# A change to a kernel

A Trainium2 kernel in raw Bass. Each change is traced through the code before it is run; then its result is given, and at the end why.

## The inputs

From the reference program:

~~~python
kernel_name = 'mk_adaln_d1_jaxref_r8_19fe72'
~~~

The reference program's inputs, by name, type and shape:

~~~text
L0_attn_x: float32 [8, 512, 256]
L0_attn_Wq: float32 [2048, 256]
L0_attn_Wk: float32 [512, 256]
L0_attn_Wv: float32 [512, 256]
L0_attn_Wo: float32 [256, 2048]
L0_ffn_gate_w: float32 [15, 256]
L0_ffn_w1: float32 [15, 176, 256]
L0_ffn_w2: float32 [15, 256, 176]
L0_ffn_w3: float32 [15, 176, 256]
L0_ffn_sw1: float32 [176, 256]
L0_ffn_sw2: float32 [256, 176]
L0_ffn_sw3: float32 [176, 256]
L0_c: float32 [8, 256]
L0_wmod: float32 [256, 1536]
~~~

## The kernel

This version passes the check below. Parts that the changes do not touch are left out, as marked.

~~~python
import math
from contextlib import ExitStack
import concourse.bass as bass
from concourse import mybir
def adaln_moe_kernel(nc, x, c_t, wmod, wqkv_t, wo_t, gate_t, w13_t, w2_t, rope, tabc, tokc, out):
    fp32, f16, bf16, u32 = mybir.dt.float32, mybir.dt.float16, mybir.dt.bfloat16, mybir.dt.uint32
    ALU, ACT, AX = mybir.AluOpType, mybir.ActivationFunctionType, mybir.AxisListType
    B, S, D = x.shape
    TT = S // 128
    KK = D // 128
    HD = 128
    NKV = 4
    NH = 16
    GRP = NH // NKV
    NQK = NKV + NH
    NPROJ = (NQK + NKV) * HD
    VAT = NQK * HD
    E = gate_t.shape[1]
    NE = E + 1
    INTER = 176
    HI = INTER // 2
    T = B * S
    W = D + 4
    REG = T + 128
    SH0 = E * REG
    NSH = T // 128
    PAD0 = SH0 + T
    FAR = 1 << 20
    NRT = NT_ROUTED
    NT = NSH + NRT
    RSLOTS = 4
    STAGES = 4
    UNR = 8
    WSCALE = 16.0
    PSCALE = 1024.0
    SCALE = 1.0 / math.sqrt(HD)
    EPS = 1e-5
    NEG = -1e30
    P_AT = [0, 128, 384, 768]
    PT_AT = [0, 512, 1024, 896]
    PW = 1280
    ctx = ExitStack()
    with ctx:
        def sb(name, shape, dt, stack=ctx):
            return stack.enter_context(nc.sbuf_tensor(name, shape, dt))
        def sem(name):
            return ctx.enter_context(nc.semaphore(name))
        xs = sb("xs", [128, B * TT, D], fp32)
# ... lines 49 to 53 left out
        p1 = ExitStack()
# ... lines 55 to 70 left out
        hT_hi = sb("hT_hi", [128, KK, S], f16, p1)
        hT_lo = sb("hT_lo", [128, KK, S], f16, p1)
        gate_f = sb("gate_f", [128, KK, E], fp32, p1)
        gate_hi = sb("gate_hi", [128, KK, E], f16, p1)
        gate_lo = sb("gate_lo", [128, KK, E], f16, p1)
        xn = sb("xn", [128, TT, D], fp32, p1)
        hm_b = sb("hm_b", [128, TT, W], fp32, p1)
        rt2 = sb("rt2", [128, 2, S], fp32, p1)
        hc = rt2[:, :, :].rearrange("p a b -> p (a b)").rearrange("p (t d) -> p t d", d=D)
        rows_b = sb("rows_b", [128, 3, D], fp32, p1)
        ones = sb("ones", [128, 128], f16, p1)
        upper = sb("upper", [128, 128], f16, p1)
        maskb = sb("maskb", [128, 128], bf16, p1)
# ... lines 84 to 95 left out
        rep = sb("rep", [128, 2, TT, 24], fp32, p1)
        mx8 = sb("mx8", [128, 2, TT, 8], fp32, p1)
        hot = sb("hot", [128, 3, TT, E], fp32, p1)
        hot16 = sb("hot16", [128, TT, E], f16, p1)
        posa = sb("posa", [128, 3, TT, E], fp32, p1)
        posf = sb("posf", [128, 2, TT], fp32, p1)
        idxs = sb("idxs", [128, 2, TT], u32, p1)
        wtp = sb("wtp", [128, 2, TT], fp32, p1)
        lsum = sb("lsum", [128, 3, TT], fp32, p1)
        cT = sb("cT", [128, KK, B], fp32, p1)
        cE = sb("cE", [128, KK, B], fp32, p1)
        siluT = sb("siluT", [128, KK, B], fp32, p1)
        p1.close()
        p2 = ExitStack()
        stage = sb("stage", [128, STAGES, NE * INTER], fp32, p2)
        w13_hi = sb("w13_hi", [128, KK, NE * 2 * INTER], f16, p2)
        w2_hi = sb("w2_hi", [HI, 2, NE * D], f16, p2)
        w13_lo = sb("w13_lo", [128, KK, NE * 2 * INTER], f16, p2)
        w2_lo = sb("w2_lo", [HI, 2, NE * D], f16, p2)
        xt = sb("xt", [128, UNR, W], fp32, p2)
        ys = sb("ys", [128, UNR, D], fp32, p2)
        tcnt = sb("tcnt", [128, 5, E], fp32, p2)
        tcol = sb("tcol", [NRT, 6], fp32, p2)
        thot = sb("thot", [NRT, 2, E], fp32, p2)
        trow = sb("trow", [NRT, 128], fp32, p2)
        rowno = sb("rowno", [128, NRT], fp32, p2)
        tab_e = sb("tab_e", [1, NT], u32, p2)
        tab_r = sb("tab_r", [1, NT], u32, p2)
        runu = sb("runu", [1, NE], u32, p2)
        zrow = sb("zrow", [128, W], fp32, p2)
        xT_hi = sb("xT_hi", [128, 2, KK, 128], f16, p2)
# ... lines 127 to 130 left out
        gain = sb("gain", [128, UNR], fp32, p2)
        hh = sb("hh", [128, 2, INTER], fp32, p2)
        aT_hi = sb("aT_hi", [HI, 2, 2, 128], f16, p2)
        aT_lo = sb("aT_lo", [HI, 2, 2, 128], f16, p2)
        p2.close()
        p3 = ExitStack()
        yk = sb("yk", [128, 2, 3, TT, D], fp32, p3)
        gbr = sb("gbr", [128, 2, D], fp32, p3)
        yo = sb("yo", [128, 2, TT, D], fp32, p3)
        p3.close()
        wst = [pr[:, :, :].rearrange("p a b -> p (a b)")[:, 6 * D:6 * D + NPROJ], xs[:, TT:TT + NPROJ // D, :].rearrange("p a b -> p (a b)")]
        wo_st = qk_hi[:, 0:16, :].rearrange("p a b -> p (a b)").bitcast(fp32)
        wmod_st = qk_lo[:, 0:12, :].rearrange("p a b -> p (a b)").bitcast(fp32)
        mrow = pr[0:B, :, :].rearrange("p a b -> p (a b)")[:, 0:6 * D]
        mneg = v_hi[0:B, :, :].rearrange("p a b -> p (a b)").bitcast(fp32)[:, 0:D]
        mabs = v_lo[0:B, :, :].rearrange("p a b -> p (a b)").bitcast(fp32)[:, 0:D]
        mneg2 = v_hi[0:B, :, :].rearrange("p a b -> p (a b)").bitcast(fp32)[:, D:2 * D]
        mabs2 = v_lo[0:B, :, :].rearrange("p a b -> p (a b)").bitcast(fp32)[:, D:2 * D]
        ps = ctx.enter_context(nc.psum_tensor("ps", [128, 8, 512], fp32))
        mscr = nc.dram_tensor("mod_rows", (B, 6 * D), fp32, kind="Internal").ap()
        hd = nc.dram_tensor("expert_in", (NE * REG, W), fp32, kind="Internal").ap()
        yd = nc.dram_tensor("results", (3 * T, D), fp32, kind="Internal").ap()
        s_cmod = sem("s_cmod")
        s_x0, s_xr = sem("s_x0"), sem("s_xr")
        s_wq, s_wo, s_small = sem("s_wq"), sem("s_wo"), sem("s_small")
        s_const = sem("s_const")
        s_whi, s_wlo = sem("s_whi"), sem("s_wlo")
        s_cexp, s_silu, s_modmm, s_mod = sem("s_cexp"), sem("s_silu"), sem("s_modmm"), sem("s_mod")
# ... lines 159 to 179 left out
        s_scat, s_shst = sem("s_scat"), sem("s_shst")
# ... lines 181 to 185 left out
        s_ld = [sem(f"s_ld{r}") for r in range(UNR)]
        s_t1, s_t1hi, s_t1lo = sem("s_t1"), sem("s_t1hi"), sem("s_t1lo")
        s_up, s_sg, s_hh = sem("s_up"), sem("s_sg"), sem("s_hh")
        s_t2, s_t2hi, s_t2lo = sem("s_t2"), sem("s_t2hi"), sem("s_t2lo")
        s_dn = sem("s_dn")
        s_ev = sem("s_ev")
        s_st = [sem(f"s_st{r}") for r in range(UNR)]
        s_sel1 = sem("s_sel1")
        s_sel = sem("s_sel")
        s_home = [sem(f"s_home{r}") for r in range(UNR)]
        s_gat = sem("s_gat")
        s_sh = [sem("s_sh0"), sem("s_sh1")]
        s_c1, s_c2, s_c3, s_yo = sem("s_c1"), sem("s_c2"), sem("s_c3"), sem("s_yo")
        s_out = [sem("s_out0"), sem("s_out1")]
        SLOTS = 2
        QBANKS = 4
        PTB = 3
        HEAD0 = 6
        SPANS = ((0, NKV * HD, WSCALE), (NKV * HD, VAT, WSCALE * SCALE), (VAT, NPROJ, WSCALE))
        NPIECE = 3 * KK + 2
        ROUTE = 8
        PIECE = NE * INTER
# ... lines 208 to 212 left out
        STRIPS = [3, 0, 2, 1]
        S_BANK = {3: (0, 0), 0: (1, 0), 2: (1, 128), 1: (2, 0)}
        E_DONE = {3: 1, 0: 3, 1: 4}
        R_AT = 384
        S_READY = {3: 1, 0: 2, 2: 2, 1: 3}
        M_READY = {3: 1, 0: 3, 2: 3, 1: 4}
        PT_BANK = [(3, 0), (4, 0), (5, 0), (4, 384)]
        PT_EVAC = [(3, 0, 512), (4, 512, 512), (5, 1024, 256)]
        C_E0, C_K, C_TRI, C_J, C_SE, C_SR = 0, 16, 48, 48 + E * E, 48 + E * E + NRT, 48 + E * E + NRT + NSH
        xd = x.rearrange("b (t p) d -> p (b t) d", p=128)
        od = out.rearrange("b (t p) d -> p (b t) d", p=128)
        hsh = hd[SH0:SH0 + T, 0:D].rearrange("(t p) d -> p t d", p=128)
        ysd = yd.rearrange("(k t p) d -> p k t d", k=3, p=128)
        block = ctx.enter_context(nc.Block())
        def stages(u, r, routed=None):
            for what, d in (("t1", 2), ("up", 1), ("t2", 0), ("dn", -1)):
                n = u * UNR + (1 + r + d)
                if not isinstance(u, int):
                    yield what, n, (1 + r + d) % UNR, u + (1 + r + d) // UNR, routed
                elif 0 <= n < NT:
                    yield what, n, n % UNR, n // UNR, n >= NSH
        def run_tiles(eng, tile_step):
            for r in range(1, UNR):
                tile_step(-1, r)
            with eng.Fori(0, NSH // UNR - 1) as u:
                for r in range(UNR):
                    tile_step(u, r, False)
            for u in (NSH // UNR - 1, NSH // UNR):
                for r in range(UNR):
                    tile_step(u, r)
            with eng.Fori(NSH // UNR + 1, NT // UNR - 1) as u:
                for r in range(UNR):
                    tile_step(u, r, True)
            for r in range(UNR):
                tile_step(NT // UNR - 1, r)
        def pst1(m):
            return ps[:, m % 2, 0:KK * 128].rearrange("p (k t) -> p k t", k=KK)
        def pst2(m):
            return ps[0:HI, 4 + m % 2, 0:2 * 128].rearrange("p (k t) -> p k t", k=2)
        def carrier():
            nc.vector.tensor_copy(carry[:, 0:1], ident[:, 0:1])
        def pool_carrier(k=1):
            return nc.gpsimd.tensor_tensor(carry[:, k:k + 1], ident[:, 0:1], ident[:, 1:2], ALU.add)
        @block.sync
        def _(sp):
            sp.sem_inc(s_shst, 16)
            for r in range(UNR):
                sp.sem_inc(s_st[r], 16)
            for r in range(2):
                sp.sem_inc(s_out[r], 16)
            sp.dma_start(cT[:, :, :], c_t.rearrange("(k p) b -> p k b", p=128)).then_inc(s_cmod, 16)
            sp.dma_start(wmod_st.rearrange("p (k n) -> p k n", k=KK),
                         wmod.rearrange("(k p) n -> p k n", p=128)).then_inc(s_cmod, 16)
            sp.dma_start(xs[:, 0:TT, :], xd[:, 0:TT, :]).then_inc(s_x0, 16)
            for k in range(KK):
                sp.dma_start(wst[k], wqkv_t[k * 128:(k + 1) * 128, :]).then_inc(s_wq, 16)
            sp.dma_start(ropes[:, :, :], rope.rearrange("c p s -> p c s")).then_inc(s_small, 16)
            sp.dma_start(gate_f[:, :, :], gate_t.rearrange("(k p) e -> p k e", p=128)).then_inc(s_small, 16)
            sp.dma_start(tc[:, :], tabc.rearrange("(a n) -> a n", a=1).to_broadcast([128, tabc.shape[0]])).then_inc(s_small, 16)
            sp.dma_start(tok[:, :], tokc[:, :]).then_inc(s_small, 16)
            sp.dma_start(wo_st.rearrange("p (h d) -> p h d", h=NH),
                         wo_t.rearrange("(h p) d -> p h d", p=128)).then_inc(s_wo, 16)
            sp.wait_ge(s_mod, MODSTEPS)
            sp.dma_start(mscr[:, :], mrow).then_inc(s_mscr, 16)
            sp.wait_ge(s_mscr, 16)
            def mod_rows(dst, b, a, n, done):
                sp.dma_start(dst, mscr[bass.ds(b, 1), a * D:(a + n) * D].to_broadcast([128, n * D])).then_inc(done, 16)
            ra, rb = (t[:, :, :].rearrange("p a b -> p (a b)") for t in (rows_a, rows_b))
            mod_rows(ra, 0, 0, 2, s_ra)
            mod_rows(rb, 0, 2, 3, s_rb)
            sp.wait_ge(s_wlo, NPIECE)
            sp.dma_start(xs[:, TT:, :], xd[:, TT:, :]).then_inc(s_xr, 16)
            sp.wait_ge(s_hma, 1)
            mod_rows(ra, 1, 0, 2, s_ra)
            with sp.Fori(0, B - 2) as b:
# ... lines 288 to 290 left out
                mod_rows(rb, b + 1, 2, 3, s_rb)
                sp.dma_start(hsh[:, bass.ds(b * TT, TT), :], hm_b[:, :, 0:D]).then_inc(s_shst, 16)
            sp.wait_ge(s_hmb, B - 1)
            mod_rows(rb, B - 1, 2, 3, s_rb)
            sp.dma_start(hsh[:, (B - 2) * TT:(B - 1) * TT, :], hm_b[:, :, 0:D]).then_inc(s_shst, 16)
            def stage_piece(n):
                hi, lo, p, w = P2[n]
                src = w13_t[n // 2, :, (n % 2) * w:(n % 2 + 1) * w] if n < 2 * KK else \
                    w2_t[(n - 2 * KK) // 2, :, (n % 2) * w:(n % 2 + 1) * w]
                sp.dma_start(stage[0:p, n % STAGES, 0:w], src).then_inc(s_w2st[n % STAGES], 16)
# ... lines 301 to 309 left out
            sp.wait_ge(s_hmb, B)
            sp.dma_start(hsh[:, (B - 1) * TT:, :], hm_b[:, :, 0:D]).then_inc(s_shst, 16)
            for n in range(STAGES + 3, NP2):
                sp.wait_ge(s_w2lo, n - STAGES + 1)
                stage_piece(n)
            sp.wait_ge(s_shst, 16 * (B + 1))
            sp.wait_ge(s_tab, TABSTEPS)
            def load(j, r, w):
                at = sp.value_load(tab_r[0:1, bass.ds(j, 1)], min_val=0, max_val=PAD0)
                sp.dma_start(xt[:, r, 0:w], hd[bass.ds(at, 128), 0:w]).then_inc(s_ld[r], 16)
            def store(j, r):
                sp.wait_ge(s_ev, j + (1 + SLOTS))
                sp.dma_start(yd[bass.ds(j * 128 + 2 * T, 128), :], ys[:, r, :]).then_inc(s_st[r], 16)
            for r in range(UNR):
                load(r, r, D)
            with sp.Fori(0, NSH // UNR - 1) as u:
                for r in range(UNR):
                    sp.wait_ge(s_t1, u * UNR + (r + 1))
                    load(u * UNR + (r + UNR), r, D)
                    store(u * UNR + r, r)
            sp.wait_ge(s_pad, 16 * NE)
            sp.wait_ge(s_sent, B + 1)
            for r in range(UNR):
                sp.wait_ge(s_t1, NSH - UNR + r + 1)
                load(NSH + r, r, W)
                store(NSH - UNR + r, r)
            with sp.Fori(NSH // UNR, NT // UNR - 1) as u:
                for r in range(UNR):
                    sp.wait_ge(s_t1, u * UNR + (r + 1))
                    sp.wait_ge(s_sel, u * UNR + (r + 1))
                    load(u * UNR + (r + UNR), r, W)
            for r in range(UNR):
                sp.wait_ge(s_st[r], 16 * (NSH // UNR + 1))
                sp.wait_ge(s_home[r], 16 * (NRT // UNR))
            def fetch(b, r):
                for k in range(3):
                    sp.dma_start(yk[:, r, k, :, :], ysd[:, k, bass.ds(b * TT, TT), :]).then_inc(s_sh[r], 16)
                sp.dma_start(gbr[:, r, :], mscr[bass.ds(b, 1), 5 * D:6 * D].to_broadcast([128, D])).then_inc(s_sh[r], 16)
            fetch(0, 0)
            fetch(1, 1)
            with sp.Fori(0, B // 2 - 1) as u:
                for r in range(2):
                    sp.wait_ge(s_yo, u * 2 + (r + 1))
                    sp.dma_start(od[:, bass.ds(u * 2 * TT + r * TT, TT), :], yo[:, r, :, :]).then_inc(s_out[r], 16)
                    fetch(u * 2 + (r + 2), r)
            for r in range(2):
                sp.wait_ge(s_yo, B - 1 + r)
                sp.dma_start(od[:, (B - 2 + r) * TT:(B - 1 + r) * TT, :], yo[:, r, :, :]).then_inc(s_out[r], 16)
            for r in range(2):
                sp.wait_ge(s_out[r], 16 * (B // 2 + 1))
        @block.gpsimd
        def _(pool):
            pool.sem_inc(s_rt2, SLOTS)
            pool.sem_inc(s_sent, 1)
            pool.sem_inc(s_gat, 1)
            nc.gpsimd.memset(ident[:, :], 0.0).then_inc(s_const, 1)
            nc.gpsimd.memset(identb[:, :], 0.0).then_inc(s_const, 1)
            nc.gpsimd.memset(maskb[:, :], 0.0).then_inc(s_const, 1)
            nc.gpsimd.memset(cst[:, 0, :], EPS).then_inc(s_const, 1)
            nc.gpsimd.memset(cst[:, 1, :], -0.5).then_inc(s_const, 1)
            nc.gpsimd.memset(prob[:, :, :], -1.0).then_inc(s_const, 1)
            nc.gpsimd.memset(mx8[:, :, :, :], -1.0).then_inc(s_const, 1)
            nc.gpsimd.memset(ones[:, :], 1.0).then_inc(s_const, 1)
            pool.wait_ge(s_const, 8)
            for m in (ident, identb):
# ... lines 375 to 380 left out
            def inverse_std(n):
                pool.wait_ge(s_mv, n + 1)
                nc.gpsimd.tensor_tensor(vare[:, :], mv[:, :, 1], cst[:, 0, :], ALU.add).then_inc(s_var, 1)
                pool.wait_ge(s_var, n + 1)
                nc.gpsimd.tensor_tensor(rstd[:, :], vare[:, :], cst[:, 1, :], ALU.pow).then_inc(s_rstd, 1)
            def modulate(b):
                pool.wait_ge(s_xn, b + 1)
                pool.wait_ge(s_rb, b * 16 + 16)
                nc.gpsimd.tensor_tensor(hc[:, :, :], xn[:, :, :], rows_b[:, 2:3, :].to_broadcast([128, TT, D]),
                                        ALU.mult).then_inc(s_hc, 1)
            def modulate_rest(b):
                pool.wait_ge(s_hc, b + 1)
                pool.wait_ge(s_shst, b * 16 + 16)
                pool.wait_ge(s_sent, b + 1)
                nc.gpsimd.tensor_tensor(hm_b[:, :, 0:D], hc[:, :, :], rows_b[:, 1:2, :].to_broadcast([128, TT, D]),
                                        ALU.add).then_inc(s_hmb, 1)
            def rope_tile(b, n, r):
                pool.wait_ge(s_qsw, n + (b * NQK + 1))
                pool.wait_ge(s_rot, n + (b * NQK + 1))
                nc.gpsimd.tensor_tensor(rt2[:, r, :], qsw[:, r, :], ropes[:, 1, :], ALU.mult).then_inc(s_rt2, 1)
            def rope_tiles(b, std=None):
                with pool.Fori(0, NQK // 2 - 2) as u:
                    for r in range(2):
                        rope_tile(b, u * 2 + r, r)
                for t in range(NQK - 4, NQK):
                    rope_tile(b, t, t % 2)
                if std is not None:
                    inverse_std(std)
            def normalise(b, h, slot):
                for q, i in enumerate(STRIPS):
                    w = 128 * (i + 1)
                    p = pr[:, slot, P_AT[i]:P_AT[i] + w]
                    if q == 0:
                        pool.wait_ge(s_rinv, h + (b * NH + 1))
                    last = nc.gpsimd.tensor_tensor(p, p, rinv[:, slot, i:i + 1].to_broadcast([128, w]), ALU.mult)
                last.then_inc(s_norm, 1)
            def scatter(i):
                for k in range(2):
                    nc.gpsimd.indirect_dma_start(
                        out=hd[:, :], out_offset=bass.IndirectOffsetOnAxis(ap=idxs[:, k, i:i + 1], axis=0),
                        in_=hm_b[:, i, :], in_offset=None).then_inc(s_scat, 16)
            def begin_scatter(b):
                pool.wait_ge(s_idx, b + 1)
                pool.wait_ge(s_hmb, b + 1)
                pool_carrier()
            def end_scatter(b):
                pool.wait_ge(s_scat, b * (16 * 2 * TT) + 16 * 2 * TT)
                pool_carrier(2).then_inc(s_sent, 1)
# ... lines 429 to 450 left out
            with pool.Fori(0, B - 1) as b:
                inverse_std(b * 2 + 1)
                rope_tiles(b + 1, b * 2 + 2)
                pool.wait_ge(s_rot, b * NQK + (2 * NQK + SLOTS))
                modulate(b)
                attention(b + 1, b)
# ... lines 457 to 464 left out
            pool.wait_ge(s_shst, 16 * (B + 1))
            nc.gpsimd.memset(zrow[:, 0:D], 0.0).then_inc(s_zero, 1)
            nc.gpsimd.memset(zrow[:, D:D + 1], -1.0).then_inc(s_zero, 1)
            nc.gpsimd.memset(zrow[:, D + 1:D + 2], float(FAR)).then_inc(s_zero, 1)
            nc.gpsimd.memset(zrow[:, D + 2:W], 0.0).then_inc(s_zero, 1)
            pool.wait_ge(s_tab, 2)
            pool.wait_ge(s_zero, 4)
            with pool.Fori(0, NE) as e:
                at = pool.value_load(runu[0:1, bass.ds(e, 1)], min_val=0, max_val=PAD0)
                pool.dma_start(hd[bass.ds(at, 128), :], zrow[:, :]).then_inc(s_pad, 16)
            with pool.Fori(0, NRT // UNR) as u:
                for r in range(UNR):
                    pool.wait_ge(s_ev, u * UNR + (NSH + r + 1 + SLOTS))
                    pool.wait_ge(s_gat, u * UNR + (r + 1))
                    pool_carrier().then_inc(s_gat, 1)
                    nc.gpsimd.indirect_dma_start(
                        out=yd[:, :], out_offset=bass.IndirectOffsetOnAxis(ap=goal[:, r:r + 1], axis=0),
                        in_=ys[:, r, :], in_offset=None, bounds_check=2 * T - 1,
                        oob_is_err=False).then_inc(s_home[r], 16)
            with pool.Fori(0, B // 2) as u:
                for r in range(2):
                    pool.wait_ge(s_sh[r], u * 64 + 64)
                    nc.gpsimd.tensor_tensor(yk[:, r, 0, :, :], yk[:, r, 0, :, :], yk[:, r, 1, :, :],
                                            ALU.add).then_inc(s_c1, 1)
        @block.scalar
        def _(act):
            act.sem_inc(s_exp, TT)
            act.wait_ge(s_cmod, 32)
            nc.scalar.activation(cE[:, :, :], cT[:, :, :], ACT.Exp, scale=-1.0).then_inc(s_cexp, 1)
            act.wait_ge(s_wq, 32)
            for k in range(KK):
                for a, b, f in SPANS:
                    nc.scalar.activation(wqkv_hi[:, k, a:b], wst[k][:, a:b], ACT.Copy,
                                         scale=f).then_inc(s_whi, 1)
            act.wait_ge(s_wo, 16)
            nc.scalar.activation(wo_hi[:, :, :].rearrange("p a b -> p (a b)"), wo_st, ACT.Copy,
                                 scale=WSCALE).then_inc(s_whi, 1)
            act.wait_ge(s_small, 64)
            nc.scalar.activation(gate_hi[:, :, :], gate_f[:, :, :], ACT.Copy, scale=WSCALE).then_inc(s_whi, 1)
            def transposed_hi(n, bank):
                for k in range(KK):
                    act.wait_ge(s_tr, n * KK + (k + 1))
                    nc.scalar.copy(hT_hi[:, k, :], ps[:, bank + k, :]).then_inc(s_trhi, 1)
            def swap(b, n, bank, slot):
                act.wait_ge(s_qmm, n + (b * NQK + 1))
                act.wait_ge(s_rt2, n + (b * NQK + 1))
                nc.scalar.copy(qsw[0:64, slot, :], ps[64:128, bank, :])
                nc.scalar.copy(qsw[64:128, slot, :], ps[0:64, bank, :]).then_inc(s_qsw, 1)
            def rot_hi(b, n, slot):
                act.wait_ge(s_rot, n + (b * NQK + 1 + SLOTS))
                nc.scalar.copy(qk_hi[:, n, :], rt1[:, slot, :]).then_inc(s_qhi, 1)
            def projections(b):
# ... lines 517 to 530 left out
            def exps(H, slot, strips=STRIPS):
                for i in strips:
                    bank, col = S_BANK[i]
                    w = 128 * (i + 1)
                    act.wait_ge(s_max, H * TT + M_READY[i])
                    nc.scalar.activation(pr[:, slot, P_AT[i]:P_AT[i] + w], ps[:, bank, col:col + w], ACT.Exp,
                                         bias=negm[:, slot, i:i + 1],
                                         accum_out=rsum[:, slot, i:i + 1]).then_inc(s_exp, 1)
            def transposed_p(H, slot):
                for n, (bank, at, w) in enumerate(PT_EVAC):
                    act.wait_ge(s_pt, H * PTB + (n + 1))
                    nc.scalar.activation(pt_hi[:, slot, at:at + w], ps[:, bank, 0:w], ACT.Copy,
                                         scale=PSCALE).then_inc(s_pthi, 1)
            def head(b, h, r, last=False, logits=None):
                H = h + b * NH
# ... lines 546 to 557 left out
            def router_exps(b):
                act.wait_ge(s_route, b * ROUTE + 2)
                for i in range(TT):
                    nc.scalar.activation(ex[:, i, 0:E], lg[:, i, 0:E], ACT.Exp, bias=lsum[:, 0, i:i + 1],
                                         accum_out=lsum[:, 1, i:i + 1]).then_inc(s_lgex, 1)
# ... lines 563 to 585 left out
            def weights_hi(n):
                hi, lo, p, w = P2[n]
                act.wait_ge(s_w2st[n % STAGES], 16 * (n // STAGES + 1))
                nc.scalar.activation(hi, stage[0:p, n % STAGES, 0:w], ACT.Copy, scale=WSCALE).then_inc(s_w2hi, 1)
            for n in range(STAGES):
                weights_hi(n)
# ... lines 592 to 595 left out
            def tile_step(u, r, routed=None):
                for what, n, m, q, home in stages(u, r, routed):
                    if what == "t1":
                        act.wait_ge(s_t1, n + 1)
                        nc.scalar.copy(xT_hi[:, m % 2, :, :], pst1(m)).then_inc(s_t1hi, 1)
                    if what == "up":
                        act.wait_ge(s_up, n + 1)
                        nc.scalar.activation(sg[:, m % 2, :], ps[:, 2 + m % 2, 0:INTER], ACT.Silu,
                                             scale=1.0 / WSCALE).then_inc(s_sg, 1)
                    if what == "t2":
                        act.wait_ge(s_t2, n + 1)
                        nc.scalar.copy(aT_hi[:, m % 2, :, :], pst2(m)).then_inc(s_t2hi, 1)
            run_tiles(act, tile_step)
        @block.vector
        def _(dve):
            dve.sem_inc(s_rot, SLOTS)
            dve.sem_inc(s_olo, SLOTS)
            dve.sem_inc(s_ev, SLOTS)
            dve.sem_inc(s_rt1, QBANKS)
            dve.sem_inc(s_ptlo, PTB)
            dve.sem_inc(s_sel, NSH)
            dve.sem_inc(s_qlo, RSLOTS)
            dve.wait_ge(s_const, 12)
            dve.wait_ge(s_cexp, 1)
            nc.vector.tensor_scalar(siluT[:, :, :], cE[:, :, :], 1.0, None, ALU.add).then_inc(s_silu, 1)
            dve.wait_ge(s_silu, 1)
            nc.vector.reciprocal(cE[:, :, :], siluT[:, :, :]).then_inc(s_silu, 1)
            dve.wait_ge(s_silu, 2)
            nc.vector.tensor_tensor(siluT[:, :, :], cE[:, :, :], cT[:, :, :], ALU.mult).then_inc(s_silu, 1)
            def statistics(n, t):
                carrier()
                for i in range(TT):
                    last = nc.vector.bn_stats(bst[:, i, :], xs[:, t + i, :])
                last.then_inc(s_bn, 1)
                dve.wait_ge(s_bn, n + 1)
                carrier()
                for i in range(TT):
                    last = nc.vector.bn_aggr(mv[:, i, :], bst[:, i, :])
                last.then_inc(s_mv, 1)
# ... lines 635 to 647 left out
            def normalise(n, t, b):
                dve.wait_ge(s_mv, n + 1)
                dve.wait_ge(s_rstd, n + 1)
                for i in range(TT):
                    last = nc.vector.tensor_scalar(xn[:, i, :], xs[:, t + i, :], mv[:, i, 0:1], rstd[:, i:i + 1],
                                                   ALU.subtract, ALU.mult)
                last.then_inc(s_xn, 1)
# ... lines 655 to 681 left out
            def other_weights_lo():
                dve.wait_ge(s_whi, n + 1)
                nc.vector.scalar_tensor_tensor(wo_lo[:, :, :].rearrange("p a b -> p (a b)"), wo_st, WSCALE,
                                               wo_hi[:, :, :].rearrange("p a b -> p (a b)"),
                                               ALU.mult, ALU.subtract).then_inc(s_wlo, 1)
                dve.wait_ge(s_whi, n + 2)
                nc.vector.scalar_tensor_tensor(gate_lo[:, :, :], gate_f[:, :, :], WSCALE, gate_hi[:, :, :],
                                               ALU.mult, ALU.subtract).then_inc(s_wlo, 1)
                dve.wait_ge(s_wlo, NPIECE)
                dve.wait_ge(s_small, 64)
                nc.vector.tensor_copy(run[:, :], tc[:, C_E0:C_E0 + E]).then_inc(s_run, 1)
            def transposed_lo(n, bank):
                for k in range(KK):
                    dve.wait_ge(s_trhi, n * KK + (k + 1))
                    nc.vector.tensor_tensor(hT_lo[:, k, :], ps[:, bank + k, :], hT_hi[:, k, :],
                                            ALU.subtract).then_inc(s_trlo, 1)
            def rot_cos(b, n, bank, slot):
                dve.wait_ge(s_qsw, n + (b * NQK + 1))
                dve.wait_ge(s_qlo, n + (b * NQK + 1))
                nc.vector.tensor_tensor(rt1[:, slot, :], ps[:, bank, :], ropes[:, 0, :],
                                        ALU.mult).then_inc(s_rt1, 1)
            def rot_sum(b, n, slot):
                dve.wait_ge(s_rt1, n + (b * NQK + 1 + QBANKS))
                dve.wait_ge(s_rt2, n + (b * NQK + 1 + SLOTS))
                nc.vector.tensor_tensor(rt1[:, slot, :], rt1[:, slot, :], rt2[:, slot % 2, :],
                                        ALU.add).then_inc(s_rot, 1)
            def rot_lo(b, n, slot):
                dve.wait_ge(s_qhi, n + (b * NQK + 1))
                nc.vector.tensor_tensor(qk_lo[:, n, :], rt1[:, slot, :], qk_hi[:, n, :],
                                        ALU.subtract).then_inc(s_qlo, 1)
# ... lines 712 to 730 left out
            def values_lo(b, tiles):
                for m in tiles:
                    dve.wait_ge(s_vhi, b * TT + (m + 1))
                    nc.vector.scalar_tensor_tensor(v_lo[:, m, :], ps[:, 4 + m, :], 1.0 / WSCALE, v_hi[:, m, :],
                                                   ALU.mult, ALU.subtract).then_inc(s_vlo, 1)
            def maxima(H, slot, strips=STRIPS, rows_of=None):
                for i in strips:
                    bank, col = S_BANK[i]
                    dve.wait_ge(s_sc, H * 3 + S_READY[i])
                    if rows_of is not None and i == 1:
                        expert_rows(rows_of)
                    nc.vector.tensor_reduce(negm[:, slot, i:i + 1], ps[:, bank, col:col + 128 * (i + 1)], AX.X,
                                            ALU.max, negate=True).then_inc(s_max, 1)
            def inverse(H, slot):
                dve.wait_ge(s_exp, H * TT + 2 * TT)
                nc.vector.reciprocal(rinv[:, slot, :], rsum[:, slot, :]).then_inc(s_rinv, 1)
            def transposed_p(H, slot, parts=range(PTB)):
                for n in parts:
                    bank, at, w = PT_EVAC[n]
                    dve.wait_ge(s_pthi, H * PTB + (n + 1))
                    nc.vector.scalar_tensor_tensor(pt_lo[:, slot, at:at + w], ps[:, bank, 0:w], PSCALE,
                                                   pt_hi[:, slot, at:at + w], ALU.mult, ALU.subtract).then_inc(s_ptlo, 1)
            def head(b, h, r, last=False, rows_of=None):
                H = h + b * NH
# ... lines 755 to 794 left out
            def residual(b):
                dve.wait_ge(s_op, b * NH + NH)
                dve.wait_ge(s_rb, b * 16 + 16)
                nc.vector.scalar_tensor_tensor(xn[:, :, :], ps[:, 0:TT, 0:D], 1.0 / WSCALE,
                                               rows_b[:, 0:1, :].to_broadcast([128, TT, D]),
                                               ALU.mult, ALU.mult).then_inc(s_opev, 1)
                dve.wait_ge(s_opev, b + 1)
                nc.vector.tensor_tensor(xs[:, bass.ds(b * TT, TT), :], xs[:, bass.ds(b * TT, TT), :], xn[:, :, :],
                                        ALU.add).then_inc(s_x2, 1)
                dve.wait_ge(s_x2, b + 1)
            def router_logits(b):
                dve.wait_ge(s_lgmm, b + 1)
                nc.vector.tensor_scalar(lg[:, :, 0:E], ps[:, 7, 0:TT * 16].rearrange("p (t e) -> p t e", e=16)[:, :, 0:E],
                                        1.0 / WSCALE, None, ALU.mult).then_inc(s_route, 1)
                dve.wait_ge(s_route, b * ROUTE + 1)
                nc.vector.tensor_reduce(lsum[:, 0, :], lg[:, :, 0:E], AX.X, ALU.max, negate=True).then_inc(s_route, 1)
# ... lines 811 to 840 left out
            def expert_rows(b):
                dve.wait_ge(s_posmm, b + 1)
                dve.wait_ge(s_run, b + 1)
                nc.vector.tensor_tensor(posa[:, 2, :, :], ps[:, 2, R_AT:R_AT + TT * 16].rearrange("p (t e) -> p t e", e=16)[:, :, 0:E],
                                        run[:, :].unsqueeze(1).to_broadcast([128, TT, E]), ALU.add).then_inc(s_p1, 1)
                dve.wait_ge(s_p1, b * 5 + 2)
                nc.vector.tensor_tensor(run[:, :], run[:, :], ps[:, 2, R_AT + TT * 16:R_AT + TT * 16 + E], ALU.add).then_inc(s_run, 1)
            def router_rows(b):
                nc.vector.tensor_tensor(posa[:, 0, :, :], posa[:, 2, :, :], hot[:, 1, :, :], ALU.mult).then_inc(s_p1, 1)
                nc.vector.tensor_tensor(posa[:, 1, :, :], posa[:, 2, :, :], hot[:, 0, :, :], ALU.mult).then_inc(s_p1, 1)
                dve.wait_ge(s_p1, b * 5 + 4)
                nc.vector.tensor_reduce(posf[:, :, :], posa[:, 0:2, :, :], AX.X, ALU.add).then_inc(s_p1, 1)
                dve.wait_ge(s_p1, b * 5 + 5)
                dve.wait_ge(s_sent, b + 1)
                nc.vector.tensor_copy(hm_b[:, :, D], posf[:, 1, :])
                nc.vector.tensor_copy(hm_b[:, :, D + 1], tok[:, bass.ds(b * TT, TT)])
                nc.vector.tensor_copy(hm_b[:, :, D + 2], wtp[:, 0, :])
                nc.vector.tensor_tensor(hm_b[:, :, D + 3], wtp[:, 1, :], wtp[:, 0, :], ALU.subtract)
                nc.vector.tensor_copy(idxs[:, :, :], posf[:, :, :]).then_inc(s_idx, 1)
# ... lines 860 to 871 left out
            def weights_lo(n):
                hi, lo, p, w = P2[n]
                dve.wait_ge(s_w2hi, n + 1)
                nc.vector.scalar_tensor_tensor(lo, stage[0:p, n % STAGES, 0:w], WSCALE, hi, ALU.mult,
                                               ALU.subtract).then_inc(s_w2lo, 1)
# ... lines 877 to 891 left out
            def then(ins):
                step[0] += 1
                ins.then_inc(s_tab, 1)
                dve.wait_ge(s_tab, step[0])
            def row(t, shape, axis=None):
                return t.unsqueeze(axis).to_broadcast(shape)
# ... lines 898 to 934 left out
            def tile_step(u, r, routed=None):
                for what, n, m, q, home in stages(u, r, routed):
                    if what == "t1":
# ... lines 938 to 940 left out
                        if home:
# ... lines 942 to 945 left out
                            if not isinstance(n, int) or n >= NSH + UNR:
                                dve.wait_ge(s_home[m], (q - NSH // UNR) * 16)
                            nc.vector.scalar_tensor_tensor(goal[:, m:m + 1], second[:, m:m + 1], float(T),
                                                           xt[:, m, D + 1:D + 2], ALU.mult, ALU.add)
                            nc.vector.scalar_tensor_tensor(gain[:, m:m + 1], second[:, m:m + 1], xt[:, m, D + 3:D + 4],
                                                           xt[:, m, D + 2:D + 3], ALU.mult, ALU.add).then_inc(s_sel, 1)
                    if what == "up":
                        dve.wait_ge(s_sg, n + 1)
# ... lines 954 to 956 left out
                        dve.wait_ge(s_t2hi, n + 1)
                        nc.vector.tensor_tensor(aT_lo[:, m % 2, :, :], pst2(m), aT_hi[:, m % 2, :, :],
                                                ALU.subtract).then_inc(s_t2lo, 1)
                    if what == "dn":
                        dve.wait_ge(s_dn, n + 1)
                        if not home:
                            dve.wait_ge(s_st[m], q * 16 + 16)
                            nc.vector.tensor_scalar(ys[:, m, :], ps[:, 6 + m % 2, 0:D], 1.0 / WSCALE, None,
                                                    ALU.mult).then_inc(s_ev, 1)
                            continue
                        if isinstance(n, int) and n < NSH + UNR:
                            dve.wait_ge(s_st[m], NSH // UNR * 16 + 16)
                        else:
                            dve.wait_ge(s_home[m], (q - NSH // UNR) * 16)
                        nc.vector.tensor_scalar(ys[:, m, :], ps[:, 6 + m % 2, 0:D], gain[:, m:m + 1], 1.0 / WSCALE,
                                                ALU.mult, ALU.mult).then_inc(s_ev, 1)
            run_tiles(dve, tile_step)
            def combine(b, u, r):
                dve.wait_ge(s_c1, b + 1)
                total = yk[:, r, 0, :, :]
                nc.vector.tensor_tensor(total, total, yk[:, r, 2, :, :], ALU.add).then_inc(s_c2, 1)
                dve.wait_ge(s_c2, b + 1)
                nc.vector.tensor_tensor(total, total, gbr[:, r:r + 1, :].to_broadcast([128, TT, D]), ALU.mult).then_inc(s_c3, 1)
                dve.wait_ge(s_c3, b + 1)
                dve.wait_ge(s_out[r], u * 16 + 16)
                nc.vector.tensor_tensor(yo[:, r, :, :], total, xs[:, bass.ds(b * TT, TT), :], ALU.add).then_inc(s_yo, 1)
            with dve.Fori(0, B // 2) as u:
                for r in range(2):
                    combine(u * 2 + r, u, r)
        @block.tensor
        def _(pe):
            def split_product(dst, a_hi, a_lo, b_hi, b_lo, first, last):
                nc.tensor.matmul(dst, a_hi, b_hi, start=first, stop=False, skip_group_check=True)
                nc.tensor.matmul(dst, a_hi, b_lo, start=False, stop=False, skip_group_check=True)
                return nc.tensor.matmul(dst, a_lo, b_hi, start=False, stop=last, skip_group_check=True)
# ... lines 992 to 999 left out
            def transposes(hm, b):
                pe.wait_ge(*((s_hma, b + 1) if hm is hm_a else (s_hmb, b + 1)))
                for k in range(KK):
                    for i in range(TT):
                        last = nc.tensor.transpose(ps[:, 6 + k, i * 128:(i + 1) * 128],
                                                   hm[:, i, k * 128:(k + 1) * 128], ident[:, :])
                    last.then_inc(s_tr, 1)
            def project(b, u):
                for r in range(4):
                    pe.wait_ge(s_rt1, u * 4 + (b * NQK + r + 1))
                    w = bass.ds(u * 512 + r * 128, 128)
                    for k in range(KK):
                        last = split_product(ps[:, 4 + r, :], wqkv_hi[:, k, w], wqkv_lo[:, k, w],
                                             hT_hi[:, k, :], hT_lo[:, k, :], k == 0, k == KK - 1)
                    last.then_inc(s_qmm, 1)
            def project_v(b):
                for m in range(TT):
                    pe.wait_ge(s_rt1, b * NQK + (NQK - TT + m + 1 + QBANKS))
                    t = slice(m * 128, (m + 1) * 128)
                    for k in range(KK):
                        last = split_product(ps[:, 4 + m, :], hT_hi[:, k, t], hT_lo[:, k, t], wqkv_hi[:, k, VAT:],
                                             wqkv_lo[:, k, VAT:], k == 0, k == KK - 1)
                    last.then_inc(s_vmm, 1)
            def project_out(b, h, first=False):
                pe.wait_ge(s_olo, h + (b * NH + 1 + SLOTS))
                for i in range(TT):
                    t = slice(i * 128, (i + 1) * 128)
                    last = split_product(ps[:, i, 0:D], qk_hi[:, h + NKV, t], qk_lo[:, h + NKV, t], wo_hi[:, h, :],
                                         wo_lo[:, h, :], first, True)
                last.then_inc(s_op, 1)
# ... lines 1030 to 1045 left out
            def transpose_p(b, h, r):
                H = h + b * NH
# ... lines 1048 to 1058 left out
            def head(b, h, r, g, last=False, marks=None, routed=None):
                H = h + b * NH
# ... lines 1061 to 1095 left out
            def logits(b, n):
                pe.wait_ge(s_trlo, n * KK + KK)
                for i in range(TT):
                    t = slice(i * 128, (i + 1) * 128)
                    for k in range(KK):
                        last = split_product(ps[:, 7, i * 16:i * 16 + E], hT_hi[:, k, t], hT_lo[:, k, t],
                                             gate_hi[:, k, :], gate_lo[:, k, :], k == 0, k == KK - 1)
                last.then_inc(s_lgmm, 1)
            def count(b):
                pe.wait_ge(s_route, b * ROUTE + ROUTE)
                for i in range(TT):
                    at = R_AT + i * 16
                    for j in range(i + 1):
                        nc.tensor.matmul(ps[:, 2, at:at + E], (upper if j == i else ones)[:, :], hot16[:, j, :],
                                         start=(j == 0), stop=(j == i), skip_group_check=True)
                at = R_AT + TT * 16
                for j in range(TT):
                    last = nc.tensor.matmul(ps[:, 2, at:at + E], ones[:, :], hot16[:, j, :],
                                            start=(j == 0), stop=(j == TT - 1), skip_group_check=True)
                last.then_inc(s_posmm, 1)
            def out_heads(b):
                pe.wait_ge(s_exp, b * (NH * TT) + (NH * TT + TT))
                for h in range(HEAD0):
                    project_out(b, h, h == 0)
# ... lines 1120 to 1153 left out
            def load_experts(u):
                at, many = (u * UNR, min(UNR + 2, NT - u * UNR)) if isinstance(u, int) else (u * UNR, UNR + 2)
                _, values = nc.values_load_multi_w_load_instructions(
                    tab_e[0:1, bass.ds(at, many)], engines=(mybir.EngineType.PE,), min_val=0, max_val=NE - 1)
                experts.clear()
                experts.update(enumerate(values))
# ... lines 1160 to 1191 left out
NT_ROUTED = 80
MODSTEPS = 15
TABCOLS = 19
TABSTEPS = 24
def _perm(w, heads):
    a = w.reshape(heads, 64, 2, w.shape[1])
    return a.transpose(0, 2, 1, 3).reshape(w.shape)
def kernel(**inputs):
# ... lines 1200 to 1203 left out
    B, S, D = g["L0_attn_x"].shape
    E, INTER, _ = g["L0_ffn_w1"].shape
    NE, HI = E + 1, INTER // 2
# ... lines 1207 to 1212 left out
    HD, WSCALE = 128, np.float32(16.0)
# ... lines 1214 to 1229 left out
    args = [nc.dram_tensor(k, v.shape, mybir.dt.from_np(v.dtype), kind="ExternalInput").ap() for k, v in arrays.items()]
    out = nc.dram_tensor("out", (B, S, D), mybir.dt.float32, kind="ExternalOutput").ap()
# ... lines 1232 to 1235 left out
~~~

## The check

Each version is built for the chip and then run in the instruction-level simulator with its race detector on. The run must end, and the outputs must be finite and agree with the reference within bounds. A version can fail by a data race, a semaphore race, a deadlock, NaN or inf, wrong values, a read of memory that it has not written, or a refusal by the build. The simulator fills memory that was never written with NaN and refuses most reads of bytes that still belong to an earlier tile.

## Change 1, to the kernel above

~~~diff
--- before.py
+++ after.py
@@ -114,6 +114,7 @@
         w2_lo = sb("w2_lo", [HI, 2, NE * D], f16, p2)
         xt = sb("xt", [128, UNR, W], fp32, p2)
         ys = sb("ys", [128, UNR, D], fp32, p2)
+        gates = sb("gates", [128, B, D], fp32, p2)
         tcnt = sb("tcnt", [128, 5, E], fp32, p2)
         tcol = sb("tcol", [NRT, 6], fp32, p2)
         thot = sb("thot", [NRT, 2, E], fp32, p2)
@@ -134,8 +135,7 @@
         aT_lo = sb("aT_lo", [HI, 2, 2, 128], f16, p2)
         p2.close()
         p3 = ExitStack()
-        yk = sb("yk", [128, 2, 3, TT, D], fp32, p3)
-        gbr = sb("gbr", [128, 2, D], fp32, p3)
+        yk = sb("yk", [128, 4, 2, TT, D], fp32, p3)
         yo = sb("yo", [128, 2, TT, D], fp32, p3)
         p3.close()
         wst = [pr[:, :, :].rearrange("p a b -> p (a b)")[:, 6 * D:6 * D + NPROJ], xs[:, TT:TT + NPROJ // D, :].rearrange("p a b -> p (a b)")]
@@ -149,7 +149,7 @@
         ps = ctx.enter_context(nc.psum_tensor("ps", [128, 8, 512], fp32))
         mscr = nc.dram_tensor("mod_rows", (B, 6 * D), fp32, kind="Internal").ap()
         hd = nc.dram_tensor("expert_in", (NE * REG, W), fp32, kind="Internal").ap()
-        yd = nc.dram_tensor("results", (3 * T, D), fp32, kind="Internal").ap()
+        yd = nc.dram_tensor("results", (2 * T, D), fp32, kind="Internal").ap()
         s_cmod = sem("s_cmod")
         s_x0, s_xr = sem("s_x0"), sem("s_xr")
         s_wq, s_wo, s_small = sem("s_wq"), sem("s_wo"), sem("s_small")
@@ -189,13 +189,14 @@
         s_t2, s_t2hi, s_t2lo = sem("s_t2"), sem("s_t2hi"), sem("s_t2lo")
         s_dn = sem("s_dn")
         s_ev = sem("s_ev")
-        s_st = [sem(f"s_st{r}") for r in range(UNR)]
+        s_gb = sem("s_gb")
+        s_xs = sem("s_xs")
         s_sel1 = sem("s_sel1")
         s_sel = sem("s_sel")
         s_home = [sem(f"s_home{r}") for r in range(UNR)]
         s_gat = sem("s_gat")
-        s_sh = [sem("s_sh0"), sem("s_sh1")]
-        s_c1, s_c2, s_c3, s_yo = sem("s_c1"), sem("s_c2"), sem("s_c3"), sem("s_yo")
+        s_sh = [sem(f"s_sh{r}") for r in range(4)]
+        s_c1, s_c2, s_yo = sem("s_c1"), sem("s_c2"), sem("s_yo")
         s_out = [sem("s_out0"), sem("s_out1")]
         SLOTS = 2
         QBANKS = 4
@@ -222,7 +223,7 @@
         xd = x.rearrange("b (t p) d -> p (b t) d", p=128)
         od = out.rearrange("b (t p) d -> p (b t) d", p=128)
         hsh = hd[SH0:SH0 + T, 0:D].rearrange("(t p) d -> p t d", p=128)
-        ysd = yd.rearrange("(k t p) d -> p k t d", k=3, p=128)
+        ysd = yd.rearrange("(k t p) d -> p k t d", k=2, p=128)
         block = ctx.enter_context(nc.Block())
         def stages(u, r, routed=None):
             for what, d in (("t1", 2), ("up", 1), ("t2", 0), ("dn", -1)):
@@ -256,10 +257,6 @@
         @block.sync
         def _(sp):
             sp.sem_inc(s_shst, 16)
-            for r in range(UNR):
-                sp.sem_inc(s_st[r], 16)
-            for r in range(2):
-                sp.sem_inc(s_out[r], 16)
             sp.dma_start(cT[:, :, :], c_t.rearrange("(k p) b -> p k b", p=128)).then_inc(s_cmod, 16)
             sp.dma_start(wmod_st.rearrange("p (k n) -> p k n", k=KK),
                          wmod.rearrange("(k p) n -> p k n", p=128)).then_inc(s_cmod, 16)
@@ -317,46 +314,30 @@
             def load(j, r, w):
                 at = sp.value_load(tab_r[0:1, bass.ds(j, 1)], min_val=0, max_val=PAD0)
                 sp.dma_start(xt[:, r, 0:w], hd[bass.ds(at, 128), 0:w]).then_inc(s_ld[r], 16)
-            def store(j, r):
-                sp.wait_ge(s_ev, j + (1 + SLOTS))
-                sp.dma_start(yd[bass.ds(j * 128 + 2 * T, 128), :], ys[:, r, :]).then_inc(s_st[r], 16)
             for r in range(UNR):
                 load(r, r, D)
+            sp.dma_start(gates[:, :, :], mscr[:, 5 * D:6 * D].unsqueeze(0).to_broadcast([128, B, D])).then_inc(s_gb, 16)
             with sp.Fori(0, NSH // UNR - 1) as u:
                 for r in range(UNR):
                     sp.wait_ge(s_t1, u * UNR + (r + 1))
                     load(u * UNR + (r + UNR), r, D)
-                    store(u * UNR + r, r)
             sp.wait_ge(s_pad, 16 * NE)
             sp.wait_ge(s_sent, B + 1)
             for r in range(UNR):
                 sp.wait_ge(s_t1, NSH - UNR + r + 1)
                 load(NSH + r, r, W)
-                store(NSH - UNR + r, r)
             with sp.Fori(NSH // UNR, NT // UNR - 1) as u:
                 for r in range(UNR):
                     sp.wait_ge(s_t1, u * UNR + (r + 1))
                     sp.wait_ge(s_sel, u * UNR + (r + 1))
                     load(u * UNR + (r + UNR), r, W)
             for r in range(UNR):
-                sp.wait_ge(s_st[r], 16 * (NSH // UNR + 1))
                 sp.wait_ge(s_home[r], 16 * (NRT // UNR))
-            def fetch(b, r):
-                for k in range(3):
-                    sp.dma_start(yk[:, r, k, :, :], ysd[:, k, bass.ds(b * TT, TT), :]).then_inc(s_sh[r], 16)
-                sp.dma_start(gbr[:, r, :], mscr[bass.ds(b, 1), 5 * D:6 * D].to_broadcast([128, D])).then_inc(s_sh[r], 16)
-            fetch(0, 0)
-            fetch(1, 1)
-            with sp.Fori(0, B // 2 - 1) as u:
-                for r in range(2):
-                    sp.wait_ge(s_yo, u * 2 + (r + 1))
-                    sp.dma_start(od[:, bass.ds(u * 2 * TT + r * TT, TT), :], yo[:, r, :, :]).then_inc(s_out[r], 16)
-                    fetch(u * 2 + (r + 2), r)
-            for r in range(2):
-                sp.wait_ge(s_yo, B - 1 + r)
-                sp.dma_start(od[:, (B - 2 + r) * TT:(B - 1 + r) * TT, :], yo[:, r, :, :]).then_inc(s_out[r], 16)
-            for r in range(2):
-                sp.wait_ge(s_out[r], 16 * (B // 2 + 1))
+            for b in range(B):
+                if b >= 4:
+                    sp.wait_ge(s_yo, b - 3)
+                for k in range(2):
+                    sp.dma_start(yk[:, b % 4, k, :, :], ysd[:, k, b * TT:(b + 1) * TT, :]).then_inc(s_sh[b % 4], 16)
         @block.gpsimd
         def _(pool):
             pool.sem_inc(s_rt2, SLOTS)
@@ -481,11 +462,10 @@
                         out=yd[:, :], out_offset=bass.IndirectOffsetOnAxis(ap=goal[:, r:r + 1], axis=0),
                         in_=ys[:, r, :], in_offset=None, bounds_check=2 * T - 1,
                         oob_is_err=False).then_inc(s_home[r], 16)
-            with pool.Fori(0, B // 2) as u:
-                for r in range(2):
-                    pool.wait_ge(s_sh[r], u * 64 + 64)
-                    nc.gpsimd.tensor_tensor(yk[:, r, 0, :, :], yk[:, r, 0, :, :], yk[:, r, 1, :, :],
-                                            ALU.add).then_inc(s_c1, 1)
+            for b in range(B):
+                pool.wait_ge(s_sh[b % 4], 32 * (b // 4 + 1))
+                nc.gpsimd.tensor_tensor(yk[:, b % 4, 0, :, :], yk[:, b % 4, 0, :, :], yk[:, b % 4, 1, :, :],
+                                        ALU.add).then_inc(s_c1, 1)
         @block.scalar
         def _(act):
             act.sem_inc(s_exp, TT)
@@ -606,11 +586,17 @@
                         act.wait_ge(s_t2, n + 1)
                         nc.scalar.copy(aT_hi[:, m % 2, :, :], pst2(m)).then_inc(s_t2hi, 1)
             run_tiles(act, tile_step)
+            for b in range(B):
+                act.wait_ge(s_yo, b + 1)
+                act.dma_start(od[:, b * TT:(b + 1) * TT, :], yo[:, b % 2, :, :]).then_inc(s_out[b % 2], 16)
+            for r in range(2):
+                act.wait_ge(s_out[r], 16 * (B // 2))
         @block.vector
         def _(dve):
             dve.sem_inc(s_rot, SLOTS)
             dve.sem_inc(s_olo, SLOTS)
             dve.sem_inc(s_ev, SLOTS)
+            dve.sem_inc(s_xs, UNR)
             dve.sem_inc(s_rt1, QBANKS)
             dve.sem_inc(s_ptlo, PTB)
             dve.sem_inc(s_sel, NSH)
@@ -960,29 +946,32 @@
                     if what == "dn":
                         dve.wait_ge(s_dn, n + 1)
                         if not home:
-                            dve.wait_ge(s_st[m], q * 16 + 16)
-                            nc.vector.tensor_scalar(ys[:, m, :], ps[:, 6 + m % 2, 0:D], 1.0 / WSCALE, None,
-                                                    ALU.mult).then_inc(s_ev, 1)
+                            dve.wait_ge(s_xs, n + 1)
+                            nc.vector.scalar_tensor_tensor(ys[:, m, :], ps[:, 6 + m % 2, 0:D], 1.0 / WSCALE,
+                                                           gates[:, bass.ds(q * (UNR // TT) + m // TT, 1), :].squeeze(1),
+                                                           ALU.mult, ALU.mult).then_inc(s_ev, 1)
+                            dve.wait_ge(s_ev, n + (1 + SLOTS))
+                            x_tile = xs[:, bass.ds(n, 1), :].squeeze(1)
+                            nc.vector.tensor_tensor(x_tile, x_tile, ys[:, m, :], ALU.add).then_inc(s_xs, 1)
                             continue
                         if isinstance(n, int) and n < NSH + UNR:
-                            dve.wait_ge(s_st[m], NSH // UNR * 16 + 16)
+                            dve.wait_ge(s_xs, NSH + UNR)
                         else:
                             dve.wait_ge(s_home[m], (q - NSH // UNR) * 16)
                         nc.vector.tensor_scalar(ys[:, m, :], ps[:, 6 + m % 2, 0:D], gain[:, m:m + 1], 1.0 / WSCALE,
                                                 ALU.mult, ALU.mult).then_inc(s_ev, 1)
+            dve.wait_ge(s_gb, 16)
             run_tiles(dve, tile_step)
-            def combine(b, u, r):
+            for b in range(B):
                 dve.wait_ge(s_c1, b + 1)
-                total = yk[:, r, 0, :, :]
-                nc.vector.tensor_tensor(total, total, yk[:, r, 2, :, :], ALU.add).then_inc(s_c2, 1)
+                total = yk[:, b % 4, 0, :, :]
+                nc.vector.tensor_tensor(total, total, gates[:, b:b + 1, :].to_broadcast([128, TT, D]),
+                                        ALU.mult).then_inc(s_c2, 1)
                 dve.wait_ge(s_c2, b + 1)
-                nc.vector.tensor_tensor(total, total, gbr[:, r:r + 1, :].to_broadcast([128, TT, D]), ALU.mult).then_inc(s_c3, 1)
-                dve.wait_ge(s_c3, b + 1)
-                dve.wait_ge(s_out[r], u * 16 + 16)
-                nc.vector.tensor_tensor(yo[:, r, :, :], total, xs[:, bass.ds(b * TT, TT), :], ALU.add).then_inc(s_yo, 1)
-            with dve.Fori(0, B // 2) as u:
-                for r in range(2):
-                    combine(u * 2 + r, u, r)
+                if b >= 2:
+                    dve.wait_ge(s_out[b % 2], 16 * (b // 2))
+                nc.vector.tensor_tensor(yo[:, b % 2, :, :], total, xs[:, b * TT:(b + 1) * TT, :],
+                                        ALU.add).then_inc(s_yo, 1)
         @block.tensor
         def _(pe):
             def split_product(dst, a_hi, a_lo, b_hi, b_lo, first, last):
~~~

### Trace

**Step 1, the hunks.**
- SBUF: `gates` [128,B,D] is added in `p2` after `ys`, so later `p2` tensors move up. `yk` becomes [128,4,2,TT,D] and `gbr` goes.
- DRAM: `yd` drops to 2T rows and `ysd` to k=2.
- Semaphores: `s_st` and `s_c3` go, `s_gb` and `s_xs` come, and `s_sh` has four.
- Sync: the credits on `s_st` and `s_out` go, and shared stores go. One `gates` DMA is added, and the fetch loop is static over four slots. Output stores leave.
- Pool: a static sum of two `yk` halves.
- Scalar queue: output stores and the final waits.
- Vector: credit `s_xs` = 8. Shared tiles are gated and added into `xs`. The routed wait changes and the combine is rewritten.

**Step 2, sizes.** `C_K = 16` and the pieces fit E = 16, NE = 17. KK = 2 banks in `transposes` gives D = 256, and TT = 4. `NT_ROUTED = 80` equals 2T/128 + 16 with T = 4096, so B = 8, NSH = 32, NT = 112.

The `p2` offsets in bytes are: `stage` 4·2992·4 = 47872; the four weight tensors 23936+17408+23936+17408 = 82688, total 130560; `xt` 8320, to 138880; `ys` 8192, to 147072; `gates` 8192, to 155264. The printed small tensors after it come to about 7.8 KB, and the omitted four lines appear to be small. So `p2` ends near 165 KB. With `xs` at 32768 this is about 198 KB of about 208 KiB. The omitted persistent lines 49 to 53 would have to hold over 14 KB to overflow. The visible ones (`ident`, `tc`, `tok`, `run`, `carry`) are small.

**Step 3, does p3 cover `gates`?** All three phases start at one base. `yk` is 4·2·4·256·4 = 32768 and `yo` is 8192, so `p3` ends at 40960, inside `stage` (47872). `gates` starts at 147072. It survives into the combine. `stage` was read by `weights_hi` and `weights_lo`. The fetches follow all of `s_home`, which follows the expert products and hence the weights. No overlap remains live.

**Step 4, does the `gates` DMA overwrite live p1 bytes?** It is issued after `s_shst` ≥ 16·9, `s_tab` ≥ 24 and the first eight loads. `s_shst` covers the plain stores that read `hm_b` and, through `s_hmb`, Pool's reads of `rows_b` and `rt2`; TensorE's reads of `hm_b` are behind `s_tab`. One reader is left: the last scatter, which reads `hm_b` and `idxs` and is covered by `s_sent` reaching B+1. Sync waits for that only later.

Could `gates` lie on `hm_b`? The p1 layout before `hT_hi` is in omitted lines. A rough sum of its tensors puts `hm_b` around 145 to 156 KB, so it could. In the passing code that same range held `tcnt`, `zrow`, `xT_hi` and `hh`, all but `zrow` written by Vector and Scalar during the table and the shared tiles. Those writes needed an order after the scatter too if the bytes coincide. The lines of Vector around the table (860 to 871, 877 to 891) are omitted, and `s_tab` = 24 carries whatever they wait for. The printed lines neither show a race nor exclude one, so this stays an open risk. The upward move of the smaller tensors carries the same open question.

**Step 5, source and first read of `gates`.** `mscr` was written by sync and waited by `s_mscr` ≥ 16. Columns 5D to 6D are those `gbr` used. The view [1,B,D] is broadcast to [128,B,D] and matches the destination. Vector waits `s_gb` ≥ 16 before `run_tiles`. Sync needs only `s_tab` and earlier counts to issue it, and Vector has finished those by then, so there is no cycle.

**Step 6, shared tiles.** For "dn", d = −1, so n = 8u+r, m = r, q = u. The batch index is `q * 2 + m // 4` : n=0 gives 0, n=5 gives 1, n=13 (q=1, m=5) gives 3 = 13//4, and n=31 gives 7. It is right.

`xs` column n is batch n//4, tile n%4, matching the layout of `hsh` and `xd`. Row p of tile n is token 128n+p, and the shared table starts at `SH0`.

`s_xs` starts at 8: n=0 waits 1, n=8 waits 9 (after add 0), and n=31 waits 32 (adds 0 to 23 give 32). `s_ev` starts at 2, and after tile n holds n+3, exactly the wait `n + (1 + SLOTS)`. So the add reads landed `ys`. That same-engine read needs the semaphore, as the Trainium skill's Vector page warns, and it has one.

**Step 7, operands.** The first new instruction reads one tensor from PSUM and one from SBUF, with an immediate scalar. That is legal, and its output is fp32 SBUF. The add has two SBUF inputs starting at partition 0, the same quadrant. Slices with `bass.ds(...,1)` and `.squeeze(1)` give [128,256]; whether the builder offers `squeeze` is not shown, though `unsqueeze` is used already.

**Step 8, does anything else use `xs` then?** `residual` ended each batch with `s_x2` waits on the same engine. Attention and router inputs are read before `s_tab`. No other printed queue touches `xs` here.

**Step 9, shared to routed.** Tile 32 writes `ys[:,0]` after `s_xs` ≥ 40 = 8+32, all adds done. Tile 39 likewise. Tile 40 has q = 5 and waits `s_home[0]` ≥ (5−4)·16 = 16, the first scatter. Pool still waits `s_ev` ≥ 32+1+2 for tile 32, since each tile still gives one increment. Removed stores leave no wait on `s_st`.

**Step 10, `yd`.** `bounds_check=2 * T - 1` is the new last row. Pad rows carry `FAR` and are skipped. Sync waits `s_home` ≥ 160 on all eight, 10 scatters each, before fetching.

**Step 11, fetch and sum.** Batches 0 to 3 fill slots 0 to 3, two DMAs and 32 each. Batch 4 waits `s_yo` ≥ 1, so combine 0 has read slot 0. Batch 7 waits 4. Pool waits 32 for b=0 to 3 and 64 for b=4 to 7. Second-round increments come after the first round was consumed, so counts cannot mix. `s_c1` becomes b+1, then `s_c2` b+1 orders the product before the add.

**Step 12, outputs.** Batch 2 waits `s_out[0]` ≥ 16, batch 7 waits `s_out[1]` ≥ 48: stores 1, 3, 5. The removed credit matches these counts. Scalar issues store b after `s_yo` ≥ b+1, and ends on 64 each, four stores. Could sync's wait for `s_yo` ≥ 1 block batch 0? Batch 0 was fetched before it. There is no cycle, and the scalar queue may start DMAs.

**Step 13, arithmetic.** x + g·shared + g·(r0 + r1) equals the old sum apart from fp32 rounding.

**Step 14, weighing.** No certain fault appears. The riskiest access is the `gates` DMA over old p1 bytes. It is gated by `s_shst` and by `sp.wait_ge(s_tab, TABSTEPS)`, and only the omitted lines decide whether the last scatter is covered. The ring counts, the `xs` update and the operands all close. The forecast is a pass, with a race through the alias as the leading alternative.

Verdict before the run: it passes the check (chance of passing: 66 in 100).

### Result

The version failed with a data race.

~~~text
RaceCondition: Single-core race (core 0)
WRITE(xT_hi) without proper synchronization with prior op READ(hm_b) that updates s_scat to 928, but this WRITE only waited on s_scat >= 896. The prior op is SDMA packets on SWDGE queue 0 (qPoolDynamic) engines 0,1,2,3,4,5,6,7,8,9,10,11,12,13,14,15 (#57 on engine 0).
Prior Instruction I-1140 :  PL DMACopy out=[dt.float32@expert_in_set:[[260, 67584], [1, 260]]] in=[dt.float32@hm_b_set:[[1040, 128], [1, 260]], dt.uint32@idxs_set+4:[[8, 128], [1, 1]], R[Pool_last_index_1138]] queue=qPoolDynamic mode=Copy oob_is_err=True cce_op=AluOpType.bypass single_packet=False ant_dge_precooked=False  update:S[s_scat]+=16
Current Instruction I-2348 : ACT TensorCopy wait:S[s_t1]>=2 out=[dt.float16@xT_hi_set+256:[[512, 128], [1, 256]]] in=[dt.float32@ps_set+512:[[4096, 128], [1, 256]]]  update:S[s_t1hi]++1
~~~

## Trying a fix

Scalar's copy for tile 1, the write with `s_t1` >= 2, goes to `xT_hi_set+256`; SWDGE still reads `hm_b` tile 0 for scatter 58, batch 7's second (58·16 = 928). Scalar has only 7·128 = 896 behind it. The change put the 8192-byte `gates` before `xT_hi`, shifting it onto `hm_b`; step 4 had left this open. By printed sizes `sg`, `hh`, `aT_hi` and `aT_lo` shift onto or near `hm_b` too. A repair must restore all old addresses and order any new overlap after the last scatter. Declaring `gates` last in `p2` restores them, but `gates` then likely covers `hm_b` itself. Its DMA has no wait for the scatters; `s_sent` reaches B + 1 only after `s_scat` is 1024, so sync waits for that first.

~~~diff
--- before.py
+++ after.py
@@ -115,5 +115,4 @@
         xt = sb("xt", [128, UNR, W], fp32, p2)
         ys = sb("ys", [128, UNR, D], fp32, p2)
-        gates = sb("gates", [128, B, D], fp32, p2)
         tcnt = sb("tcnt", [128, 5, E], fp32, p2)
         tcol = sb("tcol", [NRT, 6], fp32, p2)
@@ -134,4 +133,5 @@
         aT_hi = sb("aT_hi", [HI, 2, 2, 128], f16, p2)
         aT_lo = sb("aT_lo", [HI, 2, 2, 128], f16, p2)
+        gates = sb("gates", [128, B, D], fp32, p2)
         p2.close()
         p3 = ExitStack()
@@ -317,4 +317,5 @@
             for r in range(UNR):
                 load(r, r, D)
+            sp.wait_ge(s_sent, B + 1)
             sp.dma_start(gates[:, :, :], mscr[:, 5 * D:6 * D].unsqueeze(0).to_broadcast([128, B, D])).then_inc(s_gb, 16)
             with sp.Fori(0, NSH // UNR - 1) as u:
~~~

Every older `p2` tensor returns to its passing address, and the one new overlap is written after all 64 scatters. The other readers of `xn`, `hm_b` and `rt2` are behind `s_hmb`, `s_shst` and `s_tab`. The space total is unchanged. Vector holds at `s_gb` until Pool raises `s_sent`, which likely needs no shared tile, so no cycle is expected. The main risk is a second fault in the shared tiles or the combine that the early race hid. Chance of passing: 82 in 100.

The patched version passed the check.

The pass confirms that restored addresses plus the wait cure the fault; the patched version was not run on a chip. Neither the move of `gates` nor the wait was tested alone. The cause's "A repair must restore all old addresses" is false: waits on `s_sent` ahead of Scalar's and Vector's shared tiles could serve too (not run). "By printed sizes `sg`" is a guess, for its declaration is left out, and the places of `hh`, `aT_hi` and `aT_lo` rest on the same left-out lines. Given up: Vector's shared tiles can no longer overlap the last scatters.

## Why change 1 failed

The deciding rule comes from the Trainium skill's DMA page: in a wait on a DMA's semaphore only the full completion count shows that the DMA is done, so a lower count does not show that bytes it reads are free. Before the change no wait protected these lines; the lower address of `xT_hi` did. Nothing ordered the ScalarE write after the DMA's read, so a chip could scatter corrupted token rows (not run).

The trace in hindsight. Step 4 met the right hazard and left it open. It noted that the last scatter still reads `hm_b` and that sync waits for it "only later", then said "The printed lines neither show a race nor exclude one". Step 14 turned that into a pass.

Its comfort was that "In the passing code that same range held `tcnt`, `zrow`, `xT_hi` and `hh`". That was never added up. Step 2's sizes were also false: the message gives `expert_in` 67584 rows, which is 16·(4096 + 128), so NE is 16 and E is 15, not 17 and 16. Unpadded and relative to the phase base, `stage` is then 45056 and the four weight tensors 77824, so `gates` started at 139392 and ended at 147584, not 147072 and 155264. Step 3 repeats the false sizes, but its conclusion holds, since `p3` ends at 40960. The printed tensors from `tcnt` to `zrow` take 3276, so `xT_hi` started near 150860 and its slot 1 near 151372. Before the change `xT_hi` started near 142668, where the patched version puts it back.

The reported overlap puts `hm_b`'s start near 150.3 to 151.9 thousand, which agrees with the trace's rough "145 to 156 KB". The old `tcnt`, `zrow` and `xT_hi` all lay below it, so step 4's sentence on the passing code is false for those three; where `hh` lay depends on left-out lines. In the failing version `gates` itself also ended below it, so step 14 named the wrong riskiest write. Only in the patched version does `gates`, now last in `p2`, likely reach `hm_b`, and there its DMA waits for `s_sent` first.

To carry over. When a new tensor shifts later ones in a reused SBUF region, recompute which old-phase tensors the new one and each shifted one now cover. For any that an engine or a DMA may still read or write, follow the new writer's waits to the completion of that access, which for a DMA is its full count.
